# A change to a kernel

A Trainium2 kernel in raw Bass. Each change is traced through the code before it is run; then its result is given, and at the end why.

## The inputs

From the reference program:

~~~python
kernel_name = 'mk_sandwich_d1_jaxref_r8_95e8ee'
~~~

The reference program's inputs, by name, type and shape:

~~~text
L0_attn_hidden_size: float32 [4, 512, 512]
L0_attn_Wq_c: float32 [192, 512]
L0_attn_bq_c: float32 [192]
L0_attn_Wq_up: float32 [6144, 192]
L0_attn_bq_up: float32 [6144]
L0_attn_Wkv_c: float32 [128, 512]
L0_attn_bkv_c: float32 [128]
L0_attn_Wkv_up: float32 [8192, 64]
L0_attn_bkv_up: float32 [8192]
L0_attn_Wo: float32 [512, 128]
L0_attn_bo: float32 [512]
L0_ffn_w1: float32 [1376, 512]
L0_ffn_w2: float32 [1376, 512]
L0_ffn_w3: float32 [512, 1376]
~~~

## The kernel

This version passes the check below. Parts that the changes do not touch are left out, as marked.

~~~python
from contextlib import ExitStack
import numpy as np
import concourse.bass as bass
from concourse import mybir
F32 = mybir.dt.float32
F32R = mybir.dt.float32r
ALU = mybir.AluOpType
ACT = mybir.ActivationFunctionType
AX_X = mybir.AxisListType.X
P = 128
B, S, H = 4, 512, 512
TOK = B * S
NT = TOK // P
TB = S // P
HT = H // P
NH = 32
QL, C, ROPE, NOPE, VD = 192, 64, 64, 128, 128
PAIRS = NH // 2
NP = B * PAIRS
SCALE = 1.0 / float(np.sqrt(NOPE + ROPE))
EPS = 1e-5
# ... lines 22 to 29 left out
NCH = -(-(W3_AT + W3_Q * F) // CH)
QCOLS = NCH * CH
LEAD = NCH - NP
assert LEAD == 2
_NF4 = np.array([-1.0, -0.6961928009986877, -0.5250730514526367, -0.39491748809814453, -0.28444138169288635,
                 -0.18477343022823334, -0.09105003625154495, 0.0, 0.07958029955625534, 0.16093020141124725,
                 0.24611230194568634, 0.33791524171829224, 0.44070982933044434, 0.5626170039176941,
                 0.7229568362236023, 1.0], dtype=np.float32)
BOUNDS = [float(v) for v in (_NF4[:-1] + _NF4[1:]) * np.float32(0.5)]
STEPS = [float(v) for v in _NF4[1:] - _NF4[:-1]]
# ... lines 40 to 45 stand in the diff
    if not (isinstance(value, int) and value <= 0):
        engine.wait_ge(semaphore, value)
def layout(nc):
# ... lines 49 to 59 left out
    kept = put(shared, [
        ("m_all", [P, NH, 2, 2, P], F32R),
        ("q_bias", [P, NH], F32),
        ("kv_hi", [P, TOK], F32R), ("kv_lo", [P, TOK], F32R),
        ("qa_hi", [P, TOK], F32R), ("qa_lo", [P, TOK], F32R),
        ("qb", [P, TOK], F32R),
    ])
    quant = put(kept, [
        ("w_in", [P, 2, CH], F32), ("w_n", [P, CH], F32), ("below", [P, NEG, CH], F32), ("above", [P, 2, CH], F32),
        ("w_neg", [P, CH], F32), ("w_pos", [P, 2, CH], F32), ("w_out", [P, 2, CH], F32), ("w_max", [P, 2, CH // BLK], F32),
        ("w_safe", [P, CH // BLK], F32), ("w_rcp", [P, CH // BLK], F32), ("minus1", [P, CH], F32),
# ... lines 71 to 92 stand in the diff
        ("w2_hi", [P, HT, FP], F32R), ("w2_lo", [P, HT, FP], F32R),
        ("w3_hi", [P, FT, H], F32R), ("w3_lo", [P, FT, H], F32R),
    ])
    put(x1t_at, [
        ("x1t_hi", [P, HT, S], F32R), ("x1t_lo", [P, HT, S], F32R),
        ("x1", [P, 2, TB, H], F32), ("xn", [P, TB, H], F32), ("tmp", [P, 2, H], F32),
        ("gate", [P, S], F32), ("hid", [P, S], F32),
        ("h_hi", [P, 2, S], F32R), ("h_lo", [P, 2, S], F32R),
        ("wo", [P, H], F32), ("bo", [P, H], F32), ("o_now", [P, S], F32),
        ("st2", [P, TB, 6], F32), ("mv2", [P, TB, 2], F32), ("sd2", [P, TB], F32), ("rs2", [P, TB], F32),
        ("st3", [P, TB, 6], F32), ("mv3", [P, TB, 2], F32), ("sd3", [P, TB], F32), ("rs3", [P, TB], F32),
# ... lines 104 to 112 stand in the diff
    with ExitStack() as ctx:
        m = layout(nc)
        banks = ctx.enter_context(nc.psum_tensor("banks", [P, 8, 512], F32))
        inv_row = nc.dram_tensor("inv_row", (2, 2, P, TB), F32, kind="Internal").ap()
        c_rows = nc.dram_tensor("c_rows", (P, B, TB, C), F32, kind="Internal").ap()
        dq = nc.dram_tensor("dq", (P, QCOLS), F32, kind="Internal").ap()
        def sem(name):
            return ctx.enter_context(nc.semaphore(name))
        def bank(k):
            return banks[:, k, :]
# ... lines 123 to 137 stand in the diff
        m_loaded, c_loaded, wv_loaded = (
            [sem(f"{n}{u}") for u in range(2)] for n in ("m_loaded", "c_loaded", "wv_loaded"))
        q_psum, q_hi, q_split = sem("q_psum"), sem("q_hi"), sem("q_split")
        score_psum, max_done, exp_done, rcp_done = (
            sem(n) for n in ("score_psum", "max_done", "exp_done", "rcp_done"))
        inv_stored, inv_loaded = ([sem(f"{n}{u}") for u in range(2)] for n in ("inv_stored", "inv_loaded"))
        probt_psum, probt_done = sem("probt_psum"), sem("probt_done")
        ctx_psum, ctx_done, o_psum, o_added = sem("ctx_psum"), sem("ctx_done"), sem("o_psum"), sem("o_added")
        dq_loaded = [sem(f"dq_loaded{u}") for u in range(2)]
        wt_psum, wt_hi, wt_split = sem("wt_psum"), sem("wt_hi"), sem("wt_split")
        ffn_consts, x1_in, o_now_done, y_psum, y_done, fenced = (
            sem(n) for n in ("ffn_consts", "x1_in", "o_now_done", "y_psum", "y_done", "fenced"))
        ln_a_stat, ln_a_var, ln_a_std, ln_a_inv, ln_a_norm, x1_done, xn_done = (
            sem(n) for n in ("ln_a_stat", "ln_a_var", "ln_a_std", "ln_a_inv", "ln_a_norm", "x1_done", "xn_done"))
        ln_b_stat, ln_b_var, ln_b_std, ln_b_inv = (sem(n) for n in ("ln_b_stat", "ln_b_var", "ln_b_std", "ln_b_inv"))
        x1t_psum, x1t_hi_done, x1t_split = sem("x1t_psum"), sem("x1t_hi_done"), sem("x1t_split")
        gate_psum, up_psum, silu_done, hid_done, h_hi_done, h_split = (
            sem(n) for n in ("gate_psum", "up_psum", "silu_done", "hid_done", "h_hi_done", "h_split"))
        down_psum, out_read, out_done, stored = sem("down_psum"), sem("out_read"), sem("out_done"), sem("stored")
# ... lines 157 to 192 stand in the diff
                g = n % PAIRS
                sp.dma_start(m["m_now"][:, u, :, :, :, :].bitcast(F32),
                             m["m_all"][:, bass.ds(2 * g, 2), :, :, :].bitcast(F32)).then_inc(m_loaded[u], 16)
                sp.dma_start(m["bias_now"][:, u, :], m["q_bias"][:, bass.ds(2 * g, 2)]).then_inc(m_loaded[u], 16)
            def load_c(n, u, first=False):
                if not first:
                    sp.wait_ge(ctx_psum, n - 1)
                sp.dma_start(m["c_now"][:, u, :, :], c_rows[:, bass.ds(n // PAIRS, 1), :, :]).then_inc(c_loaded[u], 16)
            def load_wv(n, u, first=False):
# ... lines 202 to 216 stand in the diff
            def store_inv(n, u):
                sp.wait_ge(rcp_done, n + 1)
                sp.dma_start(inv_row[u].rearrange("s p t -> p s t"),
                             m["rinv"][:, u, :].rearrange("p (s t) -> p s t", s=2)).then_inc(inv_stored[u], 16)
            def load_inv(n, u):
                sp.wait_ge(inv_stored[u], 8 * (n - u) + 16)
                for s in range(2):
                    sp.dma_start(m["inv_sum"][s * C:(s + 1) * C, u, :],
                                 inv_row[u, s].rearrange("p t -> (p t)").partition_broadcast(C)).then_inc(inv_loaded[u], 16)
# ... lines 226 to 254 left out
            def load_x1(b):
                sp.dma_start(m["x1"][:, b % 2, :, :], x_batch[:, b, :, :]).then_inc(x1_in, 16)
            def load_dq(i, u):
                after(sp, wt_psum, 3 * i - 3)
                for k, at in ((0, W1_AT), (1, W2_AT)):
                    sp.dma_start(m["dq_in"][:, u, k, :], dq[:, bass.ds(at + i * H, H)]).then_inc(dq_loaded[u], 16)
                for q in range(W3_Q):
                    sp.dma_start(m["dq_in"][:, u, 2, q * P:(q + 1) * P],
                                 dq[:, bass.ds(W3_AT + q * F + i * P, P)]).then_inc(dq_loaded[u], 16)
# ... lines 264 to 272 left out
            for b in range(B):
# ... lines 274 to 276 left out
                if b + 2 < B:
                    load_x1(b + 2)
        @blk.tensor
        def _(pe):
            def three(o, lhs, rhs, first=True, last=True):
# ... lines 282 to 298 stand in the diff
                    for k in range(HT):
# ... lines 300 to 330 stand in the diff
                    pe.wait_ge(m_loaded[u], 16 * (n - u) + 32)
                if not (isinstance(j, int) and j == 0):
                    pe.wait_ge(q_split, j)
                tok = bass.ds((n // PAIRS) * S, S)
                w = m["m_now"]
                pe.matmul(bank(6), w[:, u, s, 0, 0, :], m["qa_lo"][:, tok], start=True, stop=False)
                pe.matmul(bank(6), w[:, u, s, 0, 1, :], m["qa_hi"][:, tok], start=False, stop=False)
                pe.matmul(bank(6), w[:, u, s, 1, 1, :], m["qb"][:, tok], start=False, stop=False)
                pe.matmul(bank(6), w[:, u, s, 1, 0, :], m["qb"][:, tok], start=False, stop=False)
                pe.matmul(bank(6), w[:, u, s, 0, 0, :], m["qa_hi"][:, tok], start=False, stop=True).then_inc(q_psum, 1)
# ... lines 341 to 358 left out
            def values(n, u):
                pe.wait_ge(ctx_done, n + 1)
                pe.wait_ge(wv_loaded[u], 8 * (n - u) + 16)
                pe.matmul(bank(7), m["wv_now"][:, u, :], m["ctx"][:, u, :], start=True, stop=True).then_inc(o_psum, 1)
            def step(n, u, first=False, last=False):
                for tau in range(8):
# ... lines 365 to 370 left out
                    tok = bass.ds((n // PAIRS) * S, S)
                    three(bank(t), (m["qe_hi"][:, s, t * P:(t + 1) * P], m["qe_lo"][:, s, t * P:(t + 1) * P]),
                          (m["kv_hi"][:, tok], m["kv_lo"][:, tok])).then_inc(score_psum, 1)
                    if not (first and tau < 4):
                        transposes(k - 4, (tau + 4) % 8)
                    if tau == 0:
                        queries(n, 1, u)
                    if tau == 1 and not (isinstance(n, int) and n < 2):
                        attend(n - 2, u, TB - 1)
                    if tau == 3 and not (isinstance(n, int) and n < 2):
                        values(n - 2, u)
                    if tau == 4 and not last:
# ... lines 383 to 392 stand in the diff
                for u in range(2):
                    step(2 * i + u, u)
            step(NP - 2, 0)
# ... lines 396 to 473 left out
            with pe.Fori(1, B - 1) as b:
                batch(b)
            batch(B - 1, True)
        @blk.scalar
# ... lines 478 to 522 stand in the diff
                    act.wait_ge(score_psum, 4 * j - 4)
                split_hi(m["qe_hi"][:, s, :], bank(6), bias=m["bias_now"][:, u, s:s + 1]).then_inc(q_hi, 1)
            def evacuate(n, tau, u):
                act.wait_ge(probt_psum, 8 * n + tau + 1)
                if tau == 0 and not (isinstance(n, int) and n < 2):
                    act.wait_ge(ctx_psum, n - 1)
                s, t = tau // 4, tau % 4
                act.activation(m["prob_t"][:, u, s, :, t * P:(t + 1) * P],
                               bank(4 + tau % 2).rearrange("p (j q) -> p j q", j=TB), ACT.Copy).then_inc(probt_done, 1)
            def step(n, u, first=False, last=False):
                for tau in range(8):
# ... lines 534 to 537 left out
                    if tau == 0 and not (isinstance(n, int) and n < 2):
                        act.wait_ge(rcp_done, n - 1)
                    if not first:
                        act.wait_ge(probt_psum, k - 7)
                    act.activation(m["prob"][:, tau, :], bank(tau % 4), ACT.Exp, bias=m["negmax"][:, tau:tau + 1],
                                   accum_out=m["rowsum"][:, u, tau:tau + 1]).then_inc(exp_done, 1)
                    if tau == 1:
# ... lines 545 to 552 stand in the diff
            with act.Fori(1, NP // 2 - 1) as i:
                for u in range(2):
# ... lines 555 to 562 left out
            act.wait_ge(bvs_done, 1)
            def sum_of_heads(b):
                after(act, y_psum, TB * b)
                act.activation(m["o_now"][:, :], m["osum"][:, bass.ds(b * S, S)], ACT.Identity,
                               bias=m["bv_sum"][:, 0:1]).then_inc(o_now_done, 1)
            def deviation(which, b, n):
# ... lines 569 to 571 left out
                act.activation(sd[:, :], mv[:, :, 1], ACT.Sqrt, bias=m["eps2"][:, 0:1]).then_inc(std, 1)
            def turned_hi(b, t):
# ... lines 574 to 576 left out
                split_hi(m["x1t_hi"][:, :, t * P:(t + 1) * P],
                         bank(2 + t % 2).rearrange("p (k q) -> p k q", k=HT)).then_inc(x1t_hi_done, 1)
            def weights_hi(i):
                for w, hi in ((0, m["w1_hi"]), (1, m["w2_hi"])):
                    act.wait_ge(wt_psum, 3 * i + w + 1)
                    split_hi(hi[:, :, bass.ds(i * P, P)],
                             bank(4 + w).rearrange("p (k q) -> p k q", k=HT)).then_inc(wt_hi, 1)
# ... lines 584 to 593 left out
            def batch(b, first=False, last=False):
                for i in range(FT):
# ... lines 596 to 603 left out
                    split_hi(m["h_hi"][:, i % 2, :], m["hid"][:, :]).then_inc(h_hi_done, 1)
# ... lines 605 to 620 left out
        def _(pool):
            def blocks(ap):
                return ap.rearrange("p (k e) -> p k e", e=BLK)
            def chunk(n, u):
                for i in range(NEG):
# ... lines 626 to 629 left out
                    pool.tensor_tensor(m["w_neg"][:, :], m["below"][:, i, :],
                                       m["minus1"][:, :] if i == 0 else m["w_neg"][:, :], ALU.add).then_inc(pool_step, 1)
                pool.wait_ge(pos_done, n + 1)
                pool.wait_ge(pool_step, (NEG + 1) * n + NEG)
                pool.tensor_tensor(m["w_neg"][:, :], m["w_neg"][:, :], m["w_pos"][:, u, :], ALU.add).then_inc(pool_step, 1)
                pool.wait_ge(pool_step, (NEG + 1) * n + NEG + 1)
                if not (isinstance(n, int) and n < 2):
                    pool.wait_ge(chunk_out[u], 8 * (n - u))
# ... lines 638 to 644 stand in the diff
                for u in range(2):
                    chunk(2 * i + u, u)
        @blk.vector
        def _(dve):
            def f32(ap):
                return ap.bitcast(F32)
            def split_lo(o, full, hi):
                return dve.tensor_tensor(o, full, f32(hi), ALU.subtract)
# ... lines 653 to 659 left out
            def chunk_guard(n, u):
                dve.wait_ge(scaled, 4 * n + 1)
                dve.scalar_tensor_tensor(out=m["w_safe"][:, :], in0=m["w_max"][:, u, :], scalar=0.0, in1=m["w_max"][:, u, :],
                                         op0=ALU.is_equal, op1=ALU.add).then_inc(scaled, 1)
            def chunk_reciprocal(n):
                dve.wait_ge(scaled, 4 * n + 2)
                dve.reciprocal(m["w_rcp"][:, :], m["w_safe"][:, :]).then_inc(scaled, 1)
            def chunk_scale(n, u):
                dve.wait_ge(scaled, 4 * n + 3)
                after(dve, pos_done, n)
                dve.tensor_tensor(blocks(m["w_n"][:, :]), blocks(m["w_in"][:, u, :]),
                                  m["w_rcp"][:, :].unsqueeze(2).to_broadcast((P, CH // BLK, BLK)),
                                  ALU.mult).then_inc(scaled, 1)
            def level(n, u, i):
# ... lines 674 to 681 left out
                dve.tensor_scalar(to, m["w_n"][:, :], BOUNDS[NEG + i], STEPS[NEG + i],
                                  ALU.is_gt, ALU.mult).then_inc(above_done, 1)
                if i < NEG:
                    after(dve, pool_step, (NEG + 1) * (n - 1) + i + 1)
                    dve.tensor_scalar(m["below"][:, i, :], m["w_n"][:, :], BOUNDS[i], STEPS[i],
                                      ALU.is_gt, ALU.mult).then_inc(below_done, 1)
                if i >= 1:
# ... lines 689 to 758 stand in the diff
                                         in1=f32(m["qe_hi"][:, s, :]), op0=ALU.add, op1=ALU.subtract).then_inc(q_split, 1)
            def invert(n, u):
                dve.wait_ge(exp_done, 8 * n + 8)
                dve.reciprocal(m["rinv"][:, u, :], m["rowsum"][:, u, :]).then_inc(rcp_done, 1)
            def normalise(n, u):
                dve.wait_ge(ctx_psum, n + 1)
                dve.wait_ge(inv_loaded[u], 16 * (n - u) + 32)
                dve.tensor_tensor(m["ctx"][:, u, :].rearrange("p (t q) -> p t q", t=TB),
                                  bank(7).rearrange("p (t q) -> p t q", t=TB),
                                  m["inv_sum"][:, u, :].rearrange("p (q t) -> p t q", t=TB), ALU.mult).then_inc(ctx_done, 1)
            def add_output(n):
                dve.wait_ge(o_psum, n + 1)
                o = m["osum"][:, bass.ds((n // PAIRS) * S, S)]
                dve.tensor_tensor(o, bank(7), o, ALU.add).then_inc(o_added, 1)
            LEVELS_AT = {1: (0,), 3: (1, 2), 4: (3,), 5: (4, 5), 6: (6,), 7: (7,)}
            assert sum(map(len, LEVELS_AT.values())) == POS
            def step(n, u, first=False, last=False):
                c = n + LEAD
                for tau in range(8):
# ... lines 778 to 781 left out
                    dve.tensor_reduce(m["negmax"][:, tau:tau + 1], bank(tau % 4), AX_X, ALU.max, negate=True).then_inc(max_done, 1)
                    if tau == 0:
                        chunk_max(c, u)
                        chunk_guard(c, u)
                        if not first:
# ... lines 787 to 804 stand in the diff
            with dve.Fori(1, NP // 2 - 1) as i:
                for u in range(2):
# ... lines 807 to 809 left out
            invert(NP - 1, 1)
            normalise(NP - 2, 0)
# ... lines 812 to 818 stand in the diff
            def aggregate(st, mv, stat, var, count):
                dve.wait_ge(stat, count)
                dve.memset(m["fence2"][:, :], 0.0)
                for t in range(TB):
                    last = dve.bn_aggr(st_mv(mv, t), st_mv(st, t))
# ... lines 824 to 826 left out
            def attention_row(b, t):
# ... lines 828 to 830 left out
                dve.tensor_tensor(rows("xn", t), bank(2 + t % 2), m["bo"][:, :], ALU.add).then_inc(y_done, 1)
            def ln_y(b):
                dve.wait_ge(y_done, TB * b + TB)
                for t in range(TB):
                    dve.bn_stats(st_mv("st2", t), rows("xn", t)).then_inc(ln_a_stat, 1)
                aggregate("st2", "mv2", ln_a_stat, ln_a_var, 2 * TB * b + TB)
            def invert_std(which, count):
# ... lines 838 to 840 left out
                dve.reciprocal(m[rs][:, :], m[sd][:, :]).then_inc(inv, 1)
                dve.wait_ge(inv, count)
            def make_x1(b):
                invert_std("a", 2 * b + 1)
                for t in range(TB):
                    dve.tensor_scalar(rows("xn", t), rows("xn", t), m["mv2"][:, t, 0:1], m["rs2"][:, t:t + 1],
                                      ALU.subtract, ALU.mult).then_inc(ln_a_norm, 1)
                dve.wait_ge(x1_in, 16 * b + 16)
                x1 = m["x1"][:, bass.ds(b % 2, 1), :, :]
                for t in range(TB):
                    dve.wait_ge(ln_a_norm, TB * b + t + 1)
                    dve.tensor_tensor(x1[:, 0, t, :], x1[:, 0, t, :], rows("xn", t), ALU.add).then_inc(x1_done, 1)
                dve.wait_ge(x1_done, TB * b + TB)
                dve.memset(m["fence2"][:, :], 0.0)
                for t in range(TB):
                    dve.bn_stats(st_mv("st2", t), x1[:, 0, t, :]).then_inc(ln_a_stat, 1)
                aggregate("st2", "mv2", ln_a_stat, ln_a_var, 2 * TB * b + 2 * TB)
            def make_xn(b):
                invert_std("a", 2 * b + 2)
                x1 = m["x1"][:, bass.ds(b % 2, 1), :, :]
                for t in range(TB):
                    dve.tensor_scalar(rows("xn", t), x1[:, 0, t, :], m["mv2"][:, t, 0:1], m["rs2"][:, t:t + 1],
                                      ALU.subtract, ALU.mult).then_inc(xn_done, 1)
# ... lines 864 to 867 left out
            def weights_lo(i):
                for w, hi, lo in ((0, m["w1_hi"], m["w1_lo"]), (1, m["w2_hi"], m["w2_lo"])):
                    dve.wait_ge(wt_hi, 3 * i + w + 1)
                    split_lo(lo[:, :, bass.ds(i * P, P)], bank(4 + w).rearrange("p (k q) -> p k q", k=HT),
                             hi[:, :, bass.ds(i * P, P)]).then_inc(wt_split, 1)
# ... lines 873 to 933 left out
def kernel(L0_attn_hidden_size, L0_attn_Wq_c, L0_attn_bq_c, L0_attn_Wq_up, L0_attn_bq_up, L0_attn_Wkv_c,
# ... lines 935 to 943 left out
    bq_c = arr(L0_attn_bq_c)
# ... lines 945 to 960 left out
        "wq_cT": rows_to_tiles(wq_c),
        "bq_c": np.stack([bq_c[:P], np.concatenate([bq_c[P:], bq_c[P:]])], axis=1),
        "wkv_cT": rows_to_tiles(arr(L0_attn_Wkv_c).T),
# ... lines 964 to 986 left out
~~~

## The check

Each version is built for the chip and then run in the instruction-level simulator with its race detector on. The run must end, and the outputs must be finite and agree with the reference within bounds. A version can fail by a data race, a semaphore race, a deadlock, NaN or inf, wrong values, a read of memory that it has not written, or a refusal by the build. The simulator fills memory that was never written with NaN and refuses most reads of bytes that still belong to an earlier tile.

## Change 1, to the kernel above

~~~diff
--- before.py
+++ after.py
@@ -40,6 +40,7 @@
 LEVELS = len(BOUNDS)
 NEG = int(np.argmin(np.abs(_NF4)))
 POS = LEVELS - NEG
+HP = PAIRS // B
 PROJECT_AT, LN_AT, X1_AT, XN_AT = 2, 6, 7, 8
 SBUF_AT, SBUF_END = 16512, 229344
 def after(engine, semaphore, value):
@@ -71,22 +72,21 @@
     ])
     put(quant, [
         ("prob", [P, 8, S], F32), ("prob_t", [P, 2, 2, TB, S], F32),
-        ("qe_hi", [P, 2, S], F32R), ("qe_lo", [P, 2, S], F32R),
+        ("bias_now", [P, 2, 2], F32), ("qe_hi", [P, 2, S], F32R), ("qe_lo", [P, 2, S], F32R),
         ("m_now", [P, 2, 2, 2, 2, P], F32R), ("wv_now", [P, 2, VD], F32), ("c_now", [P, 2, TB, C], F32),
-        ("bias_now", [P, 2, 2], F32), ("ctx", [P, 2, S], F32),
+        ("ctx", [P, 2, S], F32),
         ("inv_sum", [P, 2, S], F32),
         ("negmax", [P, 8], F32), ("rowsum", [P, 2, 8], F32), ("rinv", [P, 2, 8], F32),
     ])
     put(kept, [
+        ("x_all", [P, NT, H], F32), ("x_norm", [P, TB, H], F32),
+        ("xt_hi", [P, HT, S], F32R), ("xt_lo", [P, HT, S], F32R), ("kv_f", [P, S], F32),
+        ("wkv_hi", [P, HT, P], F32R), ("wkv_lo", [P, HT, P], F32R), ("bqc", [P, 2], F32), ("bkvc", [P, 1], F32),
+        ("wn_in", [P, HP, 2, 2 * P], F32), ("wk_in", [P, HP, 2, C], F32), ("wr_in", [P, HP, 2, 2, ROPE], F32),
+        ("bqn", [P, NH], F32), ("bqr", [P, NH], F32), ("bv", [P, NH], F32),
+        ("st1", [P, TB, 6], F32), ("mv1", [P, TB, 2], F32), ("sd1", [P, TB], F32), ("rs1", [P, TB], F32), ("eps1", [P, 1], F32), ("fence1", [P, 1], F32),
+        ("wkv", [P, HT, P], F32), ("wq_hi", [P, HT, 2 * P], F32R), ("wq_lo", [P, HT, 2 * P], F32R),
         ("c_nat", [P, B, TB, C], F32),
-        ("x_all", [P, NT, H], F32), ("x_norm", [P, TB, H], F32),
-        ("xt_hi", [P, HT, S], F32R), ("xt_lo", [P, HT, S], F32R),
-        ("wq_hi", [P, HT, 2 * P], F32R), ("wq_lo", [P, HT, 2 * P], F32R),
-        ("wkv_hi", [P, HT, P], F32R), ("wkv_lo", [P, HT, P], F32R),
-        ("kv_f", [P, S], F32), ("bqc", [P, 2], F32), ("bkvc", [P, 1], F32),
-        ("bqn", [P, NH], F32), ("bqr", [P, NH], F32), ("bv", [P, NH], F32),
-        ("wn_in", [P, 2, 2, 2 * P], F32), ("wk_in", [P, 2, 2, C], F32), ("wr_in", [P, 2, 2, 2, ROPE], F32),
-        ("st1", [P, TB, 6], F32), ("mv1", [P, TB, 2], F32), ("sd1", [P, TB], F32), ("rs1", [P, TB], F32), ("eps1", [P, 1], F32), ("fence1", [P, 1], F32),
     ])
     x1t_at = put(shared, [
         ("w1_hi", [P, HT, FP], F32R), ("w1_lo", [P, HT, FP], F32R),
@@ -104,9 +104,7 @@
         ("eps2", [P, 1], F32), ("fence2", [P, 1], F32),
     ])
     m["dq_in"] = nc.alloc_sbuf_tensor_at("dq_in", [P, 2, 3, H], F32, offset=x1t_at)
-    raw = m["x_norm"][:, :, :].rearrange("p t d -> p (t d)")
-    m["wq"] = raw[:, 0:2 * HT * P].rearrange("p (k c) -> p k c", k=HT)
-    m["wkv"] = raw[:, 2 * HT * P:3 * HT * P].rearrange("p (k c) -> p k c", k=HT)
+    m["wq"] = m["x_all"][:, NT - TB:NT, :].rearrange("p t d -> p (t d)")[:, 0:2 * HT * P].rearrange("p (k c) -> p k c", k=HT)
     return m
 def block_kernel(nc, x, wq_cT, bq_c, wkv_cT, bkv_c, wq_nope, wq_ropeT, bq_nope, bq_rope, wk_up, wv_upT, bv_up,
                  woT, bo, w_ffn, ident, out):
@@ -123,15 +121,16 @@
         x_tiles = x.rearrange("(t p) d -> t p d", p=P)
         out_tiles = out.rearrange("(b t p) d -> p b t d", p=P, t=TB)
         x_batch = x.rearrange("(b t p) d -> p b t d", p=P, t=TB)
-        consts_in, weights_in, x_in = sem("consts_in"), sem("weights_in"), sem("x_in")
+        ident_in, consts_in, wkv_in, wq_in, x_in = (sem(n) for n in ("ident_in", "consts_in", "wkv_in", "wq_in", "x_in"))
+        x0_in = [sem(f"x0_in{t}") for t in range(TB)]
         wsplit_hi, wsplit = sem("wsplit_hi"), sem("wsplit")
         ln_stat, ln_var, ln_std, ln_rcp, ln_done = (sem(n) for n in ("ln_stat", "ln_var", "ln_std", "ln_rcp", "ln_done"))
         xt_psum, xt_hi_done, xt_split = sem("xt_psum"), sem("xt_hi_done"), sem("xt_split")
         proj_psum, proj_hi, proj_split = sem("proj_psum"), sem("proj_hi"), sem("proj_split")
         kvf_done, ct_psum, c_done, c_stored = (sem(n) for n in ("kvf_done", "ct_psum", "c_done", "c_stored"))
-        head_in = [sem(f"head_in{u}") for u in range(2)]
+        head_in = [sem(f"head_in{i}") for i in range(HP)]
         mh_psum, mh_hi, mh_split = sem("mh_psum"), sem("mh_hi"), sem("mh_split")
-        bvs_done, osum_zero, rope_bias = sem("bvs_done"), sem("osum_zero"), sem("rope_bias")
+        bvs_done, dve_consts, rope_bias = sem("bvs_done"), sem("dve_consts"), sem("rope_bias")
         chunk_in, chunk_out = ([sem(f"{n}{u}") for u in range(2)] for n in ("chunk_in", "chunk_out"))
         scaled, below_done, above_done, pos_done, pool_step, chunk_done = (
             sem(n) for n in ("scaled", "below_done", "above_done", "pos_done", "pool_step", "chunk_done"))
@@ -157,36 +156,34 @@
         blk = ctx.enter_context(nc.Block())
         @blk.sync
         def _(sp):
-            for a, b_ in ((m["ident"], ident), (m["bqc"], bq_c), (m["bkvc"], bkv_c), (m["bqn"], bq_nope),
-                          (m["bv"], bv_up)):
+            for t in range(TB):
+                sp.dma_start(m["x_all"][:, t, :], x_tiles[t]).then_inc(x0_in[t], 16)
+            sp.dma_start(m["ident"][:, :], ident).then_inc(ident_in, 16)
+            for a, b_ in ((m["bqc"], bq_c), (m["bkvc"], bkv_c), (m["bqn"], bq_nope), (m["bv"], bv_up)):
                 sp.dma_start(a[:, :], b_).then_inc(consts_in, 16)
             sp.dma_start(m["bqr"][C:P, :], bq_rope).then_inc(consts_in, 16)
-            for b in range(B):
-                if b >= 1:
-                    sp.wait_ge(x_in, 16 * TB * b)
-                for t in range(TB * b, TB * b + TB):
-                    sp.dma_start(m["x_all"][:, t, :], x_tiles[t]).then_inc(x_in, 16)
-                if b == 0:
-                    sp.dma_start(m["wq"][:, :, :], wq_cT).then_inc(weights_in, 16)
-                    sp.dma_start(m["wkv"][:, :, :], wkv_cT).then_inc(weights_in, 16)
+            def load_heads(b, i):
+                two = bass.ds(2 * (HP * b + i), 2)
+                sp.dma_start(m["wn_in"][:, i, :, :], wq_nope[:, two, :]).then_inc(head_in[i], 16)
+                sp.dma_start(m["wk_in"][:, i, :, :], wk_up[:, two, :]).then_inc(head_in[i], 16)
+                sp.dma_start(m["wr_in"][:, i, :, :, :], wq_ropeT[:, two, :, :]).then_inc(head_in[i], 16)
+            for i in range(HP):
+                load_heads(0, i)
+            for b in range(1, B):
+                if b == B - 1:
+                    sp.wait_ge(wsplit, 2)
+                if b >= 2:
+                    sp.wait_ge(x_in, 16 * (b - 1))
+                sp.dma_start(m["x_all"][:, TB * b:TB * (b + 1), :], x_batch[:, b, :, :]).then_inc(x_in, 16)
+            with sp.Fori(1, B) as b:
+                for i in range(HP):
+                    sp.wait_ge(mh_split, HP * b - HP + i + 1)
+                    load_heads(b, i)
             def load_chunk(n, u):
                 sp.dma_start(m["w_in"][:, u, :], w_ffn[:, bass.ds(n * CH, CH)]).then_inc(chunk_in[u], 16)
             def store_chunk(n, u):
                 sp.wait_ge(chunk_done, n + 1)
                 sp.dma_start(dq[:, bass.ds(n * CH, CH)], m["w_out"][:, u, :]).then_inc(chunk_out[u], 16)
-            def load_heads(p, u):
-                sp.dma_start(m["wn_in"][:, u, :, :], wq_nope[:, bass.ds(2 * p, 2), :]).then_inc(head_in[u], 16)
-                sp.dma_start(m["wk_in"][:, u, :, :], wk_up[:, bass.ds(2 * p, 2), :]).then_inc(head_in[u], 16)
-                sp.dma_start(m["wr_in"][:, u, :, :, :], wq_ropeT[:, bass.ds(2 * p, 2), :, :]).then_inc(head_in[u], 16)
-            for u in range(2):
-                load_heads(u, u)
-            def part(i):
-                for u in range(2):
-                    after(sp, mh_split, 2 * i + u + 1)
-                    load_heads(2 * i + 2 + u, u)
-            part(0)
-            with sp.Fori(1, PAIRS // 2 - 1) as i:
-                part(i)
             def load_m(n, u, first=False):
                 if not first:
                     sp.wait_ge(q_split, 2 * n - 2)
@@ -202,15 +199,15 @@
                 if not first:
                     sp.wait_ge(o_psum, n - 1)
                 sp.dma_start(m["wv_now"][:, u, :], wv_upT[:, bass.ds((n % PAIRS) * VD, VD)]).then_inc(wv_loaded[u], 16)
+            sp.wait_ge(ln_done, NT)
+            for n in range(2):
+                load_chunk(n, n)
             sp.wait_ge(mh_split, PAIRS)
             sp.wait_ge(rope_bias, 1)
+            load_m(0, 0, True)
             sp.wait_ge(c_done, B)
             sp.dma_start(c_rows, m["c_nat"][:, :, :, :]).then_inc(c_stored, 16)
             sp.wait_ge(c_stored, 16)
-            sp.wait_ge(osum_zero, 3)
-            for n in range(2):
-                load_chunk(n, n)
-            load_m(0, 0, True)
             for n in range(LEAD):
                 store_chunk(n, n % 2)
                 load_chunk(n + 2, n % 2)
@@ -282,17 +279,27 @@
                 pe.matmul(o, lhs[0], rhs[1], start=first, stop=False)
                 pe.matmul(o, lhs[1], rhs[0], start=False, stop=False)
                 return pe.matmul(o, lhs[0], rhs[0], start=False, stop=last)
-            pe.wait_ge(consts_in, 96)
-            pe.wait_ge(wsplit, 2)
-            def part(b):
-                for t in range(TB):
-                    after(pe, ln_done, TB * b + t + 1)
-                    after(pe, xt_split, TB * b + max(0, t - 1))
-                    for k in range(HT):
-                        last = pe.transpose(bank(t % 2)[:, k * P:(k + 1) * P],
-                                            m["x_norm"][:, t, k * P:(k + 1) * P], m["ident"][:, :])
-                    last.then_inc(xt_psum, 1)
-                after(pe, xt_split, TB * b + TB)
+            def turn_x(b, t):
+                pe.wait_ge(ln_done, TB * b + t + 1)
+                after(pe, xt_split, TB * b + t - 1)
+                for k in range(HT):
+                    last = pe.transpose(bank(t % 2)[:, k * P:(k + 1) * P],
+                                        m["x_norm"][:, t, k * P:(k + 1) * P], m["ident"][:, :])
+                last.then_inc(xt_psum, 1)
+            def make_m(b, i):
+                p, u = HP * b + i, i % 2
+                pe.wait_ge(head_in[i], 48 * b + 48)
+                after(pe, mh_split, p - 1)
+                for h in range(2):
+                    for ab in range(2):
+                        pe.matmul(bank(6 + u)[:, (2 * h + ab) * C:(2 * h + ab + 1) * C],
+                                  m["wn_in"][:, i, h, ab * P:(ab + 1) * P], m["wk_in"][:, i, h, :],
+                                  start=True, stop=True)
+                    last = pe.matmul(bank(6 + u)[0:C, 4 * C + h:4 * C + h + 1], m["wk_in"][:, i, h, :],
+                                     m["bqn"][:, bass.ds(2 * p + h, 1)], start=True, stop=True)
+                last.then_inc(mh_psum, 1)
+            def project_x(b):
+                pe.wait_ge(xt_split, TB * b + TB)
                 after(pe, proj_split, 3 * b)
                 blocks = [(m["wkv_hi"], m["wkv_lo"], 0), (m["wq_hi"], m["wq_lo"], 0), (m["wq_hi"], m["wq_lo"], P)]
                 for j, (hi, lo, at) in enumerate(blocks):
@@ -300,31 +307,30 @@
                         last = three(bank(2 + j), (hi[:, k, at:at + P], lo[:, k, at:at + P]),
                                      (m["xt_hi"][:, k, :], m["xt_lo"][:, k, :]), k == 0, k == HT - 1)
                     last.then_inc(proj_psum, 1)
-                after(pe, kvf_done, b + 1)
+            def turn_c(b):
+                pe.wait_ge(kvf_done, b + 1)
                 after(pe, c_done, b)
                 for t in range(TB):
                     last = pe.transpose(bank(5)[:, t * P:(t + 1) * P], m["kv_f"][:, t * P:(t + 1) * P],
                                         m["ident"][:, :])
                 last.then_inc(ct_psum, 1)
-            part(0)
-            with pe.Fori(1, B) as b:
-                part(b)
-            def part(i):
-                for u in range(2):
-                    p = 2 * i + u
-                    after(pe, head_in[u], 48 * i + 48)
-                    after(pe, mh_split, 2 * i)
-                    for h in range(2):
-                        for ab in range(2):
-                            pe.matmul(bank(6 + u)[:, (2 * h + ab) * C:(2 * h + ab + 1) * C],
-                                      m["wn_in"][:, u, h, ab * P:(ab + 1) * P], m["wk_in"][:, u, h, :],
-                                      start=True, stop=True)
-                        last = pe.matmul(bank(6 + u)[0:C, 4 * C + h:4 * C + h + 1], m["wk_in"][:, u, h, :],
-                                         m["bqn"][:, bass.ds(2 * p + h, 1)], start=True, stop=True)
-                    last.then_inc(mh_psum, 1)
-            part(0)
-            with pe.Fori(1, PAIRS // 2) as i:
-                part(i)
+            def prelude(b, first=False, last=False):
+                turn_x(b, 0)
+                turn_x(b, 1)
+                if first:
+                    pe.wait_ge(consts_in, 80)
+                make_m(b, 0)
+                turn_x(b, 2)
+                make_m(b, 1)
+                turn_x(b, 3)
+                make_m(b, 2)
+                make_m(b, 3)
+                if first:
+                    pe.wait_ge(wsplit, 2)
+                project_x(b)
+                if last:
+                    queries(0, 0, 0)
+                turn_c(b)
             def queries(n, s, u):
                 j = 2 * n + s
                 if s == 0:
@@ -383,10 +389,13 @@
                         queries(n + 1, 0, 1 - u)
                     if tau >= 5 and not first:
                         attend(n - 1, 1 - u, tau - 5)
+            pe.wait_ge(ident_in, 16)
+            prelude(0, first=True)
+            with pe.Fori(1, B - 1) as b:
+                prelude(b)
+            prelude(B - 1, last=True)
             pe.wait_ge(proj_split, 3 * B)
             pe.wait_ge(c_done, B)
-            pe.wait_ge(mh_split, PAIRS)
-            queries(0, 0, 0)
             step(0, 0, first=True)
             step(1, 1)
             with pe.Fori(1, NP // 2 - 1) as i:
@@ -478,45 +487,60 @@
         def _(act):
             def split_hi(o, i, **kw):
                 return act.activation(o, i, ACT.Identity if "bias" in kw else ACT.Copy, **kw)
-            act.wait_ge(weights_in, 32)
-            split_hi(m["wkv_hi"][:, :, :], m["wkv"][:, :, :]).then_inc(wsplit_hi, 1)
-            split_hi(m["wq_hi"][:, :, :], m["wq"][:, :, :]).then_inc(wsplit_hi, 1)
-            act.wait_ge(consts_in, 96)
-            def part(b):
-                after(act, ln_var, TB * b + TB)
+            act.dma_start(m["wkv"][:, :, :], wkv_cT).then_inc(wkv_in, 16)
+            act.dma_start(m["wq"][:, :, :], wq_cT).then_inc(wq_in, 16)
+            def deviation_x(b):
+                act.wait_ge(ln_var, b + 1)
                 act.activation(m["sd1"][:, :], m["mv1"][:, :, 1], ACT.Sqrt, bias=m["eps1"][:, 0:1]).then_inc(ln_std, 1)
-                after(act, proj_psum, 3 * b)
-                for t in range(TB):
-                    after(act, xt_psum, TB * b + t + 1)
-                    split_hi(m["xt_hi"][:, :, t * P:(t + 1) * P],
-                             bank(t % 2).rearrange("p (k q) -> p k q", k=HT)).then_inc(xt_hi_done, 1)
+            def turned_x_hi(b, t):
+                act.wait_ge(xt_psum, TB * b + t + 1)
+                if t == 0:
+                    after(act, proj_psum, 3 * b)
+                split_hi(m["xt_hi"][:, :, t * P:(t + 1) * P],
+                         bank(t % 2).rearrange("p (k q) -> p k q", k=HT)).then_inc(xt_hi_done, 1)
+            def m_hi(b, i):
+                p, u = HP * b + i, i % 2
+                act.wait_ge(mh_psum, p + 1)
+                dst = m["m_all"][:, bass.ds(2 * p, 2), :, :, :].rearrange("p h a k c -> p (h a) k c")
+                act.activation(dst[:, :, 0, 0:C], bank(6 + u)[:, 0:4 * C].rearrange("p (a c) -> p a c", a=4),
+                               ACT.Copy, scale=SCALE).then_inc(mh_hi, 1)
+                act.activation(dst[:, :, 0, C:P], m["wr_in"][:, i, :, :, :].rearrange("p h a c -> p (h a) c"),
+                               ACT.Copy, scale=SCALE).then_inc(mh_hi, 1)
+                act.activation(m["q_bias"][0:C, bass.ds(2 * p, 2)], bank(6 + u)[0:C, 4 * C:4 * C + 2],
+                               ACT.Copy, scale=SCALE).then_inc(mh_hi, 1)
+            def projections_hi(b):
                 tok = bass.ds(b * S, S)
                 for j, (hi, bias) in enumerate(((m["kv_hi"], m["bkvc"][:, 0:1]), (m["qa_hi"], m["bqc"][:, 0:1]),
                                                 (m["qb"], m["bqc"][:, 1:2]))):
-                    after(act, proj_psum, 3 * b + j + 1)
+                    act.wait_ge(proj_psum, 3 * b + j + 1)
                     split_hi(hi[:, tok], bank(2 + j), bias=bias).then_inc(proj_hi, 1)
-                after(act, ct_psum, b + 1)
+                act.wait_ge(ct_psum, b + 1)
                 act.activation(m["c_nat"][:, bass.ds(b, 1), :, :],
                                bank(5).rearrange("p (a t q) -> p a t q", a=1, t=TB)[:, :, :, 0:C],
                                ACT.Copy).then_inc(c_done, 1)
-            part(0)
-            with act.Fori(1, B) as b:
-                part(b)
-            def part(i):
-                for u in range(2):
-                    p = 2 * i + u
-                    after(act, mh_psum, p + 1)
-                    dst = m["m_all"][:, bass.ds(2 * p, 2), :, :, :].rearrange("p h a k c -> p (h a) k c")
-                    act.activation(dst[:, :, 0, 0:C], bank(6 + u)[:, 0:4 * C].rearrange("p (a c) -> p a c", a=4),
-                                   ACT.Copy, scale=SCALE).then_inc(mh_hi, 1)
-                    act.activation(dst[:, :, 0, C:P], m["wr_in"][:, u, :, :, :].rearrange("p h a c -> p (h a) c"),
-                                   ACT.Copy, scale=SCALE).then_inc(mh_hi, 1)
-                    act.activation(m["q_bias"][0:C, bass.ds(2 * p, 2)], bank(6 + u)[0:C, 4 * C:4 * C + 2],
-                                   ACT.Copy, scale=SCALE).then_inc(mh_hi, 1)
-            part(0)
-            with act.Fori(1, PAIRS // 2) as i:
-                part(i)
+            def prelude(b, last=False):
+                turned_x_hi(b, 0)
+                turned_x_hi(b, 1)
+                m_hi(b, 0)
+                turned_x_hi(b, 2)
+                m_hi(b, 1)
+                turned_x_hi(b, 3)
+                m_hi(b, 2)
+                m_hi(b, 3)
+                if not last:
+                    deviation_x(b + 1)
+                projections_hi(b)
+            act.wait_ge(wkv_in, 16)
+            split_hi(m["wkv_hi"][:, :, :], m["wkv"][:, :, :]).then_inc(wsplit_hi, 1)
+            act.wait_ge(dve_consts, 1)
+            deviation_x(0)
+            act.wait_ge(wq_in, 16)
+            split_hi(m["wq_hi"][:, :, :], m["wq"][:, :, :]).then_inc(wsplit_hi, 1)
+            act.wait_ge(consts_in, 80)
             act.activation(m["q_bias"][C:P, :], m["bqr"][C:P, :], ACT.Copy, scale=SCALE).then_inc(rope_bias, 1)
+            with act.Fori(0, B - 1) as b:
+                prelude(b)
+            prelude(B - 1, last=True)
             def queries_hi(j, s, u):
                 act.wait_ge(q_psum, j + 1)
                 if not (isinstance(j, int) and j < 2):
@@ -545,8 +569,6 @@
                         queries_hi(2 * n + 1, 1, u)
                     if tau == 5 and not last:
                         queries_hi(2 * n + 2, 0, 1 - u)
-            act.wait_ge(mh_split, PAIRS)
-            act.wait_ge(proj_split, 3 * B)
             queries_hi(0, 0, 0)
             step(0, 0, first=True)
             step(1, 1)
@@ -638,7 +660,7 @@
                 pool.tensor_tensor(blocks(m["w_out"][:, u, :]), blocks(m["w_neg"][:, :]),
                                    m["w_max"][:, u, :].unsqueeze(2).to_broadcast((P, CH // BLK, BLK)),
                                    ALU.mult).then_inc(chunk_done, 1)
-            pool.wait_ge(osum_zero, 3)
+            pool.wait_ge(dve_consts, 3)
             for n in range(2):
                 chunk(n, n)
             with pool.Fori(1, NCH // 2) as i:
@@ -689,70 +711,98 @@
                     dve.wait_ge(above_done, (2 * POS - 2) * n + 2 * i)
                     dve.tensor_tensor(m["w_pos"][:, u, :], m["w_pos"][:, u, :], m["above"][:, i % 2, :],
                                       ALU.add).then_inc(above_done if i < POS - 1 else pos_done, 1)
-            dve.memset(m["eps1"][:, :], EPS).then_inc(osum_zero, 1)
-            dve.memset(m["osum"][:, :], 0.0).then_inc(osum_zero, 1)
-            dve.wait_ge(consts_in, 96)
-            dve.tensor_reduce(m["bv_sum"][:, :], m["bv"][:, :], AX_X, ALU.add).then_inc(bvs_done, 1)
-            for k, (f, hi, lo) in enumerate((("wkv", "wkv_hi", "wkv_lo"), ("wq", "wq_hi", "wq_lo"))):
-                dve.wait_ge(wsplit_hi, k + 1)
+            dve.memset(m["eps1"][:, :], EPS).then_inc(dve_consts, 1)
+            def means(b, first=False):
+                if not first:
+                    dve.wait_ge(x_in, 16 * b)
+                    dve.memset(m["fence1"][:, :], 0.0)
+                for t in range(TB):
+                    if first:
+                        dve.wait_ge(x0_in[t], 16)
+                    dve.bn_stats(m["st1"][:, t, :], x_tile(b, t)).then_inc(ln_stat, 1)
+                dve.wait_ge(ln_stat, TB * b + TB)
+                dve.memset(m["fence1"][:, :], 0.0)
+                for t in range(TB):
+                    last = dve.bn_aggr(m["mv1"][:, t, :], m["st1"][:, t, :])
+                last.then_inc(ln_var, 1)
+            def x_tile(b, t):
+                return m["x_all"][:, bass.ds(TB * b + t, 1), :].rearrange("p a d -> p (a d)")
+            def normalise_x(b):
+                dve.wait_ge(ln_std, b + 1)
+                dve.reciprocal(m["rs1"][:, :], m["sd1"][:, :]).then_inc(ln_rcp, 1)
+                dve.wait_ge(ln_rcp, b + 1)
+                after(dve, xt_psum, TB * b)
+                for t in range(TB):
+                    dve.tensor_scalar(m["x_norm"][:, t, :], x_tile(b, t), m["mv1"][:, t, 0:1], m["rs1"][:, t:t + 1],
+                                      ALU.subtract, ALU.mult).then_inc(ln_done, 1)
+            def weights_split(k, f, hi, lo):
+                dve.wait_ge(wsplit_hi, k)
                 split_lo(m[lo][:, :, :], m[f][:, :, :], m[hi][:, :, :]).then_inc(wsplit, 1)
-            dve.wait_ge(wsplit, 2)
-            def part(b):
-                after(dve, x_in, 16 * TB * b + 16 * TB)
-                after(dve, ln_done, TB * b)
-                for t in range(TB):
-                    dve.bn_stats(m["st1"][:, t, :], m["x_all"][:, bass.ds(TB * b + t, 1), :].rearrange("p a d -> p (a d)")).then_inc(ln_stat, 1)
-                after(dve, ln_stat, TB * b + TB)
-                dve.memset(m["fence1"][:, :], 0.0)
-                for t in range(TB):
-                    dve.bn_aggr(m["mv1"][:, t, :], m["st1"][:, t, :]).then_inc(ln_var, 1)
-                after(dve, ln_std, b + 1)
-                dve.reciprocal(m["rs1"][:, :], m["sd1"][:, :]).then_inc(ln_rcp, 1)
-                after(dve, ln_rcp, b + 1)
-                after(dve, xt_psum, TB * b)
-                for t in range(TB):
-                    dve.tensor_scalar(m["x_norm"][:, t, :], m["x_all"][:, bass.ds(TB * b + t, 1), :].rearrange("p a d -> p (a d)"),
-                                      m["mv1"][:, t, 0:1], m["rs1"][:, t:t + 1], ALU.subtract, ALU.mult).then_inc(ln_done, 1)
-                for t in range(TB):
-                    after(dve, xt_hi_done, TB * b + t + 1)
-                    split_lo(m["xt_lo"][:, :, t * P:(t + 1) * P], bank(t % 2).rearrange("p (k q) -> p k q", k=HT),
-                             m["xt_hi"][:, :, t * P:(t + 1) * P]).then_inc(xt_split, 1)
-                tok = bass.ds(b * S, S)
-                after(dve, proj_hi, 3 * b + 1)
+            def turned_x_lo(b, t):
+                dve.wait_ge(xt_hi_done, TB * b + t + 1)
+                split_lo(m["xt_lo"][:, :, t * P:(t + 1) * P], bank(t % 2).rearrange("p (k q) -> p k q", k=HT),
+                         m["xt_hi"][:, :, t * P:(t + 1) * P]).then_inc(xt_split, 1)
+            def m_lo(b, i):
+                p, u = HP * b + i, i % 2
+                dve.wait_ge(mh_hi, 3 * p + 3)
+                dst = m["m_all"][:, bass.ds(2 * p, 2), :, :, :].rearrange("p h a k c -> p (h a) k c")
+                dve.scalar_tensor_tensor(out=dst[:, :, 1, C:P], in0=m["wr_in"][:, i, :, :, :].rearrange("p h a c -> p (h a) c"),
+                                         scalar=SCALE, in1=f32(dst[:, :, 0, C:P]), op0=ALU.mult, op1=ALU.subtract)
+                dve.scalar_tensor_tensor(out=dst[:, :, 1, 0:C], in0=bank(6 + u)[:, 0:4 * C].rearrange("p (a c) -> p a c", a=4),
+                                         scalar=SCALE, in1=f32(dst[:, :, 0, 0:C]), op0=ALU.mult,
+                                         op1=ALU.subtract).then_inc(mh_split, 1)
+            def kv_full(b):
+                dve.wait_ge(proj_hi, 3 * b + 1)
                 after(dve, ct_psum, b)
                 dve.tensor_scalar(m["kv_f"][:, :], bank(2), m["bkvc"][:, 0:1], None, ALU.add).then_inc(kvf_done, 1)
-                for j, (lo, hi, bias, r) in enumerate(((m["kv_lo"], m["kv_hi"], m["bkvc"][:, 0:1], 0),
-                                                       (m["qa_lo"], m["qa_hi"], m["bqc"][:, 0:1], 0),
-                                                       (m["qb"], m["qb"], m["bqc"][:, 1:2], C))):
-                    after(dve, proj_hi, 3 * b + j + 1)
-                    dve.scalar_tensor_tensor(out=lo[r:P, tok], in0=bank(2 + j)[r:P, :], scalar=bias[r:P, :],
-                                             in1=f32(hi[r:P, tok]), op0=ALU.add, op1=ALU.subtract).then_inc(proj_split, 1)
-            part(0)
-            with dve.Fori(1, B) as b:
-                part(b)
-            def part(i):
-                for u in range(2):
-                    p = 2 * i + u
-                    after(dve, mh_hi, 3 * p + 3)
-                    dst = m["m_all"][:, bass.ds(2 * p, 2), :, :, :].rearrange("p h a k c -> p (h a) k c")
-                    dve.scalar_tensor_tensor(out=dst[:, :, 1, C:P], in0=m["wr_in"][:, u, :, :, :].rearrange("p h a c -> p (h a) c"),
-                                             scalar=SCALE, in1=f32(dst[:, :, 0, C:P]), op0=ALU.mult, op1=ALU.subtract)
-                    dve.scalar_tensor_tensor(out=dst[:, :, 1, 0:C], in0=bank(6 + u)[:, 0:4 * C].rearrange("p (a c) -> p a c", a=4),
-                                             scalar=SCALE, in1=f32(dst[:, :, 0, 0:C]), op0=ALU.mult,
-                                             op1=ALU.subtract).then_inc(mh_split, 1)
-            part(0)
-            with dve.Fori(1, PAIRS // 2) as i:
-                part(i)
-            dve.wait_ge(mh_split, PAIRS)
-            dve.wait_ge(c_stored, 16)
-            dve.memset(m["minus1"][:, :], float(_NF4[0])).then_inc(osum_zero, 1)
-            for n in range(LEAD):
+            def projection_lo(b, j):
+                lo, hi, bias, r = ((m["kv_lo"], m["kv_hi"], m["bkvc"][:, 0:1], 0),
+                                   (m["qa_lo"], m["qa_hi"], m["bqc"][:, 0:1], 0),
+                                   (m["qb"], m["qb"], m["bqc"][:, 1:2], C))[j]
+                dve.wait_ge(proj_hi, 3 * b + j + 1)
+                tok = bass.ds(b * S, S)
+                dve.scalar_tensor_tensor(out=lo[r:P, tok], in0=bank(2 + j)[r:P, :], scalar=bias[r:P, :],
+                                         in1=f32(hi[r:P, tok]), op0=ALU.add, op1=ALU.subtract).then_inc(proj_split, 1)
+            def lead_chunk(n):
                 chunk_max(n, n)
                 chunk_guard(n, n)
                 chunk_reciprocal(n)
                 chunk_scale(n, n)
                 for i in range(POS):
                     level(n, n, i)
+            def prelude(b, first=False, last=False):
+                turned_x_lo(b, 0)
+                turned_x_lo(b, 1)
+                m_lo(b, 0)
+                turned_x_lo(b, 2)
+                m_lo(b, 1)
+                turned_x_lo(b, 3)
+                if first:
+                    weights_split(2, "wq", "wq_hi", "wq_lo")
+                m_lo(b, 2)
+                m_lo(b, 3)
+                if last:
+                    dve.memset(m["minus1"][:, :], float(_NF4[0])).then_inc(dve_consts, 1)
+                    lead_chunk(0)
+                else:
+                    means(b + 1)
+                    normalise_x(b + 1)
+                kv_full(b)
+                projection_lo(b, 0)
+                if last:
+                    lead_chunk(1)
+                projection_lo(b, 1)
+                projection_lo(b, 2)
+            means(0, first=True)
+            weights_split(1, "wkv", "wkv_hi", "wkv_lo")
+            normalise_x(0)
+            dve.memset(m["osum"][:, :], 0.0).then_inc(dve_consts, 1)
+            dve.wait_ge(consts_in, 80)
+            dve.tensor_reduce(m["bv_sum"][:, :], m["bv"][:, :], AX_X, ALU.add).then_inc(bvs_done, 1)
+            prelude(0, first=True)
+            with dve.Fori(1, B - 1) as b:
+                prelude(b)
+            prelude(B - 1, last=True)
             def queries_lo(j, s, u):
                 dve.wait_ge(q_hi, j + 1)
                 dve.scalar_tensor_tensor(out=m["qe_lo"][:, s, :], in0=bank(6), scalar=m["bias_now"][:, u, s:s + 1],
@@ -787,18 +837,16 @@
                             invert(n - 1, 1 - u)
                     if tau == 1:
                         chunk_scale(c, u)
+                        if not (isinstance(n, int) and n < 2):
+                            normalise(n - 2, u)
                     if tau == 2:
                         queries_lo(2 * n + 1, 1, u)
-                        if not (isinstance(n, int) and n < 2):
-                            normalise(n - 2, u)
                     if tau == 4 and not (isinstance(n, int) and n < 2):
                         add_output(n - 2)
                     if tau == 6 and not last:
                         queries_lo(2 * n + 2, 0, 1 - u)
                     for i in LEVELS_AT.get(tau, ()):
                         level(c, u, i)
-            dve.wait_ge(rope_bias, 1)
-            dve.wait_ge(osum_zero, 3)
             queries_lo(0, 0, 0)
             step(0, 0, first=True)
             step(1, 1)
@@ -812,7 +860,7 @@
             add_output(NP - 2)
             normalise(NP - 1, 1)
             add_output(NP - 1)
-            dve.memset(m["eps2"][:, :], EPS).then_inc(osum_zero, 1)
+            dve.memset(m["eps2"][:, :], EPS).then_inc(dve_consts, 1)
             dve.wait_ge(ffn_consts, 32)
             def rows(name, t):
                 return m[name][:, t, :]
~~~

### Trace

1. Inventory, in diff order.
- `HP = PAIRS // B` = 16 // 4 = 4.
- Layout: `bias_now` moves in front of `qe_hi`. The prelude buffers are reordered, head buffers become 4 deep, and `wkv` gets its own bytes. `wq` becomes a view of `x_all` tiles 12..15.
- Semaphores: `ident_in`, `wkv_in`, `wq_in` and `x0_in[4]` are new, `head_in` has 4, and `osum_zero` becomes `dve_consts`.
- SP: x tiles load first, heads are refilled per batch, chunk loads come after `ln_done`, and `load_m(0,0)` comes before `c_done`.
- PE, ACT, DVE: the projection and m preludes are interleaved per batch (banks 0-1, 2-4, 5, 6-7), and `queries(0,0,0)` precedes the last `turn_c`. ACT loads `wkv` and `wq`.
- DVE: lead chunks sit inside the last prelude, `normalise` moves to tau 1, and several waits go.

2. Constants counts. `consts_in` gets bqc, bkvc, bqn, bv and bqr, five times 16 = 80. PE, ACT and DVE all wait 80. `ident_in` is 16 and PE waits for it before the first transpose. Each first x tile has its own semaphore. `x_in`: batch 1 is issued, batch 2 waits 16, batch 3 waits 32; DVE waits 16*b. No two loads in flight share a count, which is the hazard the Trainium skill's DMA page describes.

3. Does the batch 3 x load overwrite `wq` too soon? `wq` is 4*256*4 = 4096 bytes at the start of tile 12. SP waits `wsplit, 2`. The second increment is DVE's `weights_split(2, "wq", ...)`, which itself waits `wsplit_hi` 2 from ACT. Both readers have finished.

4. Head buffers. `load_heads(b, i)` waits `mh_split, HP*b - HP + i + 1`: b=1,i=0 gives 1, b=3,i=3 gives 12. That is the split of pair HP*(b-1)+i, the previous user of slot i. PE waits `48*b + 48` with three DMAs per visit. `make_m` uses bank 6+i%2 and waits `mh_split, p-1`: pair 2 waits 1, pair 15 waits 14, so the bank's previous pair is evacuated. DVE reads the bank only after `mh_hi` 3p+3, so ACT and DVE do not meet there.

5. x pipeline. `turn_x(b,t)` waits `xt_split >= 4b+t-1`: b=0,t=2 waits 1; b=1,t=0 waits 3; b=3,t=3 waits 14. Bank t%2 is free each time. `x_norm` is rewritten after `xt_psum` 4b. `xt_hi` is rewritten after `proj_psum` 3b at t=0, and `xt_lo` follows through `xt_hi_done`. Projection banks wait `proj_split` 3b, bank 5 waits `c_done` b, and `kv_f` waits `ct_psum` b.

6. Statistics. `ln_var` now rises once per batch, on the last `bn_aggr`; ACT waits b+1. `sd1` for b+1 is written after `ln_var` b+2, which DVE issues after its reciprocal of batch b. `rs1` is guarded by `ln_rcp`, and `mv1` by `ln_std`. Stats pass through `ln_stat` 4b+4, 16 at the end. These counts agree.

7. Can the preludes deadlock? For a middle trip b=1, ACT does four turns and four m's, then `deviation_x(2)`, then projections. DVE does four lows and four m's, `means(2)`, `normalise_x(2)`, then `kv_full(1)`. `deviation_x(2)` needs only `means(2)`, and `normalise_x(2)` needs `xt_psum` 8, already reached. PE is in `project_x(1)`, needing `proj_split` 3 from the previous trip. `turn_c` needs `kvf_done`, which needs only `proj_hi` 3b+1. No cycle appears. In ACT's `Fori(0, B-1)` the first `proj_psum` wait is for 0, which is met at once.

8. Last prelude. PE blocks in `queries(0,0,0)` on `m_loaded[0]` 32. SP issues it after `ln_done` 16, `mh_split` 16 and `rope_bias`, all reached before PE's `turn_c`, and SP waits `c_done` only afterwards. DVE's `lead_chunk(0)` needs `chunk_in`, issued after `ln_done` 16; `lead_chunk(1)` needs Pool steps of chunk 0, and Pool needs `dve_consts` 3 (eps1, osum, minus1), set before `lead_chunk(0)`. Progress holds.

9. Overlap of `load_m(0,0)` with live weights. It can run while PE is still in `project_x(3)`, so `wq_hi`/`wq_lo` must not lie under `m_now[:,0]` or `bias_now`. CH is left out; F tables that fit the space and LEAD == 2 suggest 256, and that is an inference. Then the 18 CH-wide rows take 18432 bytes, plus 64 to 256 for the block maxima. prob 16384 and prob_t 32768 follow, putting `bias_now` near 67650 and `m_now` at about 75856 to 76048; slot 0 is 4096 bytes and ends at 79952 to 80144. Prelude: x_all 32768, x_norm 8192, xt 16384, kv_f 2048, wkv hi/lo 4096, bqc/bkvc 12, wn 8192, wk 2048, wr 4096, three biases 384, stats about 168, `wkv` 2048: `wq_hi` starts at 80436 or a little later. The slot covers wr_in, biases, stats and `wkv` only.

10. Are those bytes dead? wr_in and wn_in are, by `mh_split` 16; bqr by `rope_bias`; bv, stats and `wkv` were read earlier on DVE, or by ACT ahead of `ln_std`/`mh_hi`. `bias_now` falls in wn_in, also finished; its old place lay further up. `m_now` slot 1, `wv_now`, `c_now` and `ctx` lie over wq_hi, wq_lo and c_nat. c_now is filled from c_rows after `c_stored`, which the printed order places after `c_done` 4 and so after `project_x(3)`. The call sites for slot 1 are left out. negmax begins past c_nat's end near 92.8 KB.

11. Chunk buffers lie inside the first 18.7 KB of `x_all`. SP's load waits `ln_done` 16, DVE's writes come after its wait for `xt_hi_done` 16, which stands on PE's wait for `ln_done` 16, and Pool's follow `below_done`. `prob` and `prob_t` are written after scores, and PE waits `proj_split` 12 and `c_done` 4 first, so banks 2-5 are free too.

12. First query. qa batch 0 is split by `proj_split` 9, waited in `project_x(3)`. Bank 6's last pair 14 is closed by `mh_split` 16 ahead of `m_loaded`. ACT's removed `mh_split` and `proj_split` waits are implied by `q_psum` and the max/score chain.

13. `normalise(n-2,u)` at tau 1 waits `ctx_psum` n-1, from `attend(n-2,u,3)` at PE's tau 1. PE's tau 0 query needs `q_split` 2n+1, given at DVE's previous tau 6. The inverse comes from `invert(n-2)` in step n-1. The postponed `queries_lo(2n+1)` is not needed by that attend on the printed lines. SP's loop order is left out; nothing printed closes a cycle.

14. Weighing: no fault was met. The riskiest access is the early `load_m(0,0,True)` against `wq_hi`, a few hundred bytes apart; `sp.wait_ge(mh_split, PAIRS)` plus the moved `bias_now` and late `wkv`/`wq_hi` placement close it, on an inferred CH. If that inference fails, a data race would come first. The forecast is a pass.

Verdict before the run: it passes the check (chance of passing: 82 in 100).

### Result

The version passed the check.

## Why change 1 passed

A near version failed with a data race:

~~~text
PsumBankConflict: PSUM bank conflict (core 0): DVE READ(banks) and the earlier Activation READ(banks) both use PSUM bank 2, partitions 0-31, and nothing orders them: the earlier instruction is Activation instruction #24 and engine DVE is only synchronized with Activation instructions through #23.
Prior Instruction I-3401 : ACT Activation out=[dt.float32r@kv_hi_54_set:R[Activation_tmp_3399][[2048, 128], [1, 512]]] in=[dt.float32@banks_set+1024:[[4096, 128], [1, 512]], dt.float32@bkvc_95_set:[[1, 128], [1, 1]], 1, 0] func=ActivationFunctionType.Identity  update:S[proj_hi]++1
[cut]
~~~

From that version to this one:

~~~diff
--- before.py
+++ after.py
@@ -73,7 +73,7 @@
     put(quant, [
         ("prob", [P, 8, S], F32), ("prob_t", [P, 2, 2, TB, S], F32),
-        ("qe_hi", [P, 2, S], F32R), ("qe_lo", [P, 2, S], F32R),
+        ("bias_now", [P, 2, 2], F32), ("qe_hi", [P, 2, S], F32R), ("qe_lo", [P, 2, S], F32R),
         ("m_now", [P, 2, 2, 2, 2, P], F32R), ("wv_now", [P, 2, VD], F32), ("c_now", [P, 2, TB, C], F32),
-        ("bias_now", [P, 2, 2], F32), ("ctx", [P, 2, S], F32),
+        ("ctx", [P, 2, S], F32),
         ("inv_sum", [P, 2, S], F32),
         ("negmax", [P, 8], F32), ("rowsum", [P, 2, 8], F32), ("rinv", [P, 2, 8], F32),
@@ -82,10 +82,10 @@
         ("x_all", [P, NT, H], F32), ("x_norm", [P, TB, H], F32),
         ("xt_hi", [P, HT, S], F32R), ("xt_lo", [P, HT, S], F32R), ("kv_f", [P, S], F32),
+        ("wkv_hi", [P, HT, P], F32R), ("wkv_lo", [P, HT, P], F32R), ("bqc", [P, 2], F32), ("bkvc", [P, 1], F32),
         ("wn_in", [P, HP, 2, 2 * P], F32), ("wk_in", [P, HP, 2, C], F32), ("wr_in", [P, HP, 2, 2, ROPE], F32),
-        ("bqn", [P, NH], F32), ("bqr", [P, NH], F32), ("bv", [P, NH], F32), ("bqc", [P, 2], F32), ("bkvc", [P, 1], F32),
+        ("bqn", [P, NH], F32), ("bqr", [P, NH], F32), ("bv", [P, NH], F32),
         ("st1", [P, TB, 6], F32), ("mv1", [P, TB, 2], F32), ("sd1", [P, TB], F32), ("rs1", [P, TB], F32), ("eps1", [P, 1], F32), ("fence1", [P, 1], F32),
-        ("wkv_hi", [P, HT, P], F32R), ("wkv_lo", [P, HT, P], F32R),
-        ("wq_hi", [P, HT, 2 * P], F32R), ("wq_lo", [P, HT, 2 * P], F32R),
-        ("c_nat", [P, B, TB, C], F32), ("wkv", [P, HT, P], F32),
+        ("wkv", [P, HT, P], F32), ("wq_hi", [P, HT, 2 * P], F32R), ("wq_lo", [P, HT, 2 * P], F32R),
+        ("c_nat", [P, B, TB, C], F32),
     ])
     x1t_at = put(shared, [
@@ -753,5 +753,5 @@
                                          op1=ALU.subtract).then_inc(mh_split, 1)
             def kv_full(b):
-                dve.wait_ge(proj_psum, 3 * b + 1)
+                dve.wait_ge(proj_hi, 3 * b + 1)
                 after(dve, ct_psum, b)
                 dve.tensor_scalar(m["kv_f"][:, :], bank(2), m["bkvc"][:, 0:1], None, ALU.add).then_inc(kvf_done, 1)
~~~

The easiest place to break is `kv_full(b)`, where DVE reads `bank(2)` for `kv_f` while ACT also reads `bank(2)` in `projections_hi`, writing `kv_hi`. Both become ready at `proj_psum` 3b+1. The passing line is `dve.wait_ge(proj_hi, 3 * b + 1)`: `proj_hi` is incremented by that ACT read itself, so DVE starts only after it completes. ACT's next reads are banks 3 and 4, and each `projection_lo(b, j)` waits `proj_hi` 3b+j+1. The kernel before the change held the same order with `after(dve, proj_hi, 3 * b + 1)`.

The near version waited `proj_psum` instead, which orders DVE behind PE only. Its message names DVE and ACT reads of bank 2, and the earlier one is the ACT instruction that writes `kv_hi` and updates `proj_hi`. The DVE instruction is cut off, but the printed lines leave only `kv_full`: DVE's other read of bank 2 in the prelude, `projection_lo(b, 0)`, waits `proj_hi` 3b+1, and no other wait differs between the two versions.

The deciding rule is in the message and in the Trainium skill's PSUM page: two engines on one bank and quadrant collide, reads against reads included.

The same diff moves `bias_now`, `bqc`, `bkvc` and the projection weights, which keeps the early `load_m(0, 0, True)` off live weights by step 9's arithmetic. No printed run shows that separately (not run).

On a chip. No chip run of this version is shown, and a pass in the simulator leaves that open.

The trace in hindsight. The forecast was right. Step 14 decided it, on the `load_m` layout. The risk shown by the near run was not tested: step 7 cites "needs only `proj_hi` 3b+1" for progress only, and no step asks whether ACT and DVE read bank 2 together. Step 4 asks that for banks 6 and 7 alone. The "only" in step 7 is also too strong: `kv_full` waits `ct_psum` b as well, which the previous batch's `turn_c` gives, so progress is not affected.

One sentence of step 2, "No two loads in flight share a count", holds for the x loads but not for every load. Five loads share `consts_in` and three share each `head_in[i]`; they are safe because the waits are for the full totals, 80 and 48b+48.

Steps 9 to 11 rest on an inferred CH and the left-out `put`; recounted with CH 256, slot 0 ends at 79952 to 80144, before `wq_hi` at 80436 or a little later. Steps 10 and 13 also name left-out lines. The pass settles these doubts for the simulator only.

To carry over. When a prelude is re-interleaved, check for each matmul or transpose result in a PSUM bank that both ACT and DVE read that the second reader waits on the first reader's own semaphore or is otherwise ordered behind that read, since a wait on that matmul's semaphore alone leaves the two reads unordered.
